# A change to a kernel

A Trainium2 kernel in raw Bass. Each change is traced through the code before it is run; then its result is given, and at the end why.

## The inputs

The reference program's inputs, by name, type and shape:

~~~text
x: float32 [6250, 256]
src: int32 [106250]
dst: int32 [106250]
edge_type_8: int32 [106250]
L0_gnn_w0: float32 [256, 256]
L0_gnn_w1: float32 [256, 256]
L1_gnn_W: float32 [8, 256, 256]
L1_gnn_attn_src: float32 [8, 32]
L1_gnn_attn_dst: float32 [8, 32]
~~~

## The kernel

This version passes the check below. Parts that the changes do not touch are left out, as marked.

~~~python
from contextlib import ExitStack
import concourse.bass as bass
from concourse import mybir
P = 128
F32 = mybir.dt.float32
BF16 = mybir.dt.bfloat16
F16 = mybir.dt.float16
I32 = mybir.dt.int32
ALU = mybir.AluOpType
ACT = mybir.ActivationFunctionType
X = mybir.AxisListType.X
BIG = 1.0e30
NO_NODE = 8191.0
LN_EPS = 1e-5
DEN_EPS = 1e-12
SLOPE = 0.2
def graph_layers(nc, x, xT, src, dst, etype, w0, w1, W, WT, attn_src, attn_dst, out):
    N, D = x.shape
    E = src.shape[0]
    R = W.shape[0]
    H, HD = attn_src.shape
    DC = D // P
    NT = -(-N // P) + 1
    NT += NT % 2
    NP_ = NT * P
    ET = -(-E // P)
    TAIL = E - (ET - 1) * P
    B = P // H
    NB = -(-(ET + NT - 2) // B)
    STEPS = B * NB
    BLK = -(-STEPS // P)
    KP = BLK * P
    FULL = (ET - 1) // P
    REST = (ET - 1) - FULL * P
    RH = R * H
    AW = D + H
    KW = 2 * P + 2
    SLOTS = B + 1
    assert D == H * HD and B * H == P
    BK = NT // 2
    SPAN = 2 * P
    KR = BLK * P
    FULLR = E // KR
    PP = 2
    TBG = PP * BLK
    TB = 2 * TBG
    NBT = -(-(-(-E // KR)) // (2 * PP))
    NG2 = 2 * NBT
    HC = P // 4
    WW = (TBG * P + BK * (2 * HC - 2)) // HC
    NPAIR = -(-BK // 2)
    HIGH = 4096
    SIDES = P // HC
    COLS = -(-((E + BK * (P - 1)) // P) // 8) * 8
# ... lines 55 to 60 stand in the diff
    GOES_AT, Q_AT = 35, 40
    assert WW <= P and COLS <= KR and OH <= 512 and E <= P * KR and NP_ * 512 < 2 ** 24
    assert WW * HC < HIGH and HIGH * HIGH <= 2 ** 24 and KR < HIGH and NPAIR <= 16
    assert OH % 4 == 0 and OH <= 512 and NT - 1 - Q_AT <= NBT // 2 and 2 * NBT * PP <= P
    def dram(name, shape, dt):
        return nc.dram_tensor(name, shape, dt, kind="Internal").ap()
    edge_rows_d = dram("edge_rows_d", [KP, 4 * P], F32)
    step_tile_d = dram("step_tile_d", [KP], I32)
    y_d = dram("y_d", [NP_, D], F32)
    ha_d = dram("ha_d", [NP_ - P, R * AW], F32)
    x1_d = dram("x1_d", [NP_, D], F32)
    kl_d = dram("kl_d", [KP * H, KW], F32)
    near_d = dram("near_d", [KP * P], BF16)
    last_d = dram("last_d", [1 + KP], F32)
    first_d = dram("first_d", [KP + 1], F32)
    whole_d = dram("whole_d", [2, KP], F32)
    level_d = dram("level_d", [KP // B, 2 * H * SLOTS], F32)
    with ExitStack() as ctx:
        def sb(name, shape, dt):
            return ctx.enter_context(nc.sbuf_tensor(name, shape, dt))
        def sem(name):
            return ctx.enter_context(nc.semaphore(name))
        nodes = sb("nodes", [P, NT * AW], F32)
        RW = 25600
        region = sb("region", [P, RW], F32)
        ZW = 4864 + NT * RH
        edge_z = sb("edge_z", [P, ZW], F32)
        type_t = sb("type_t", [P, KP], F32)
        local_t = sb("local_t", [P, KP], F32)
        idx_t = sb("idx_t", [P, KP], I32)
        ident = sb("ident", [P, P], F32)
        iota_row = sb("iota_row", [P, P], F32)
        iota_n = sb("iota_n", [P, SPAN], F32)
        pick = sb("pick", [P, H * SLOTS], F32)
        ones = sb("ones", [P, 1], F32)
        part = sb("part", [P, 1], F32)
        minus_half = sb("minus_half", [P, 2], F32)
        iota8 = sb("iota8", [P, R], F32)
        tile_row = sb("tile_row", [1, KP], I32)
        bucket_row = sb("bucket_row", [1, KR], I32)
        wab = sb("wab", [P, DC, 2 * RH], F32)
        job_row = sb("job_row", [1, 32], I32)
        ps = ctx.enter_context(nc.psum_tensor("ps", [P, 8, 512], F32))
        def view(base, at, *shape):
            n = 1
            for s in shape:
                n *= s
            v = base[:, at:at + n]
            names = "abcd"[:len(shape)]
            if len(shape) > 1:
                v = v.rearrange(f"p ({' '.join(names)}) -> p {' '.join(names)}",
                                **{k: s for k, s in zip(names, shape)})
            return v
        src_i = view(region, 0, KR).bitcast(I32)
        dst_i = view(region, KR, KR).bitcast(I32)
        loc_i = view(region, 2 * KR, KR).bitcast(I32)
        bt = view(region, 3 * KR, KR)
        v_row = view(region, 4 * KR, KR)
        q_row = view(region, 5 * KR, KR)
        inside = view(region, 6 * KR, KR)
        it_i = view(region, 8 * KR, KR).bitcast(I32)
        far = [view(region, (9 + n) * KR, KR) for n in range(2)]
        o = 11 * KR
        pair, c_row = [view(region, o + KR * n, KR) for n in range(2)]; o += 2 * KR
        pair_i, bit_i = pair.bitcast(I32), c_row.bitcast(I32)
        earlier, batch_first, batch_past = [view(region, o + P * n, P) for n in range(3)]; o += 3 * P
        before = view(region, o, BK, BK); o += BK * BK
        col_of, col_upto = [view(region, o + BLK * BK * n, BLK, BK) for n in range(2)]; o += 2 * BLK * BK
        cols_f, key, col_at, col_128, new_f, wins_to, base, rank, col_end = \
            [view(region, o + BK * n, BK) for n in range(9)]; o += 9 * BK
        cols_i = view(region, o, BK).bitcast(I32); o += BK
        ends_i = view(region, o, 2, BK).bitcast(I32); o += 2 * BK
        ends_f = view(region, o, 2, BK); o += 2 * BK
        wd = view(region, o, 2, BK); o += 2 * BK
        cnt, start = [view(region, o + 2 * NPAIR * n, NPAIR, 2) for n in range(2)]; o += 4 * NPAIR
        cnt_i = view(region, o, 2, NPAIR).bitcast(I32); o += 2 * NPAIR
        cnt_all, start_all = [view(region, o + NPAIR * n, NPAIR) for n in range(2)]; o += 2 * NPAIR
        midway = view(region, o, NPAIR); o += NPAIR
# ... lines 139 to 142 left out
        GA = o
# ... lines 144 to 147 left out
        def view16(base, at, *shape):
# ... lines 149 to 152 left out
            flat = base[:, at:at + n // 2].bitcast(F16)
# ... lines 154 to 172 left out
        at = [view16(region, GA + 2 * TB * WW + TB * HC * n, 2, TB // 2, HC, 2) for n in range(3)]
# ... lines 174 to 201 left out
        links_c = view(region, 0, 2, B)
        links_x = view(region, 2 * B, 2, H, SLOTS)
# ... lines 204 to 224 left out
        h_out = view(region, o, R, AW); o += R * AW
        h_rows = [h_out] + [view(region, o + R * AW * n, R, AW) for n in range(2)]
        assert 2 * R * AW <= 4 * D * RING
# ... lines 228 to 244 left out
        acc = view(nodes, 0, NT * AW)
        o = 0
        rows = [view(region, o + B * AW * s, B, AW) for s in range(4)]; o += 4 * B * AW
        sel = [view(region, o + 4 * P * q, 4, P) for q in range(4)]; o += 16 * P
        apart = [view(region, o + 4 * P * h, 4, P) for h in range(2)]; o += 8 * P
        near_b = [view(region, o + B * P // 2 * h, B * P // 2).bitcast(BF16) for h in range(2)]; o += B * P
        st = [view(region, o + 4 * P * q, 4, P) for q in range(4)]; o += 16 * P
        prod = view(region, o, 8, H, R); o += 8 * RH
        bsel = [view(region, o + P * h, B, H) for h in range(2)]; o += 2 * P
        tmask = [view(region, o + B * R * h, B, R) for h in range(2)]; o += 2 * B * R
        z_c = [view(region, o + P * h, B, H) for h in range(2)]; o += 2 * P
# ... lines 256 to 262 left out
        e_row = view(edge_z, o, P); o += P
# ... lines 264 to 274 left out
        fm = view(edge_z, o, H); o += H
# ... lines 276 to 289 left out
        names = """pads_set edges_in acol_in w_in iotas setup sort_ps sort_in y_ps y_done y_kept bt_made masked counted v_made
# ... lines 291 to 295 left out
            hm_made lev_ps lev_in swept picked_made fore_made drop_made carry_kept peaked shifted factors fm_made fm_ps
            scaled exps w_turned w_ready aparts sel_made acc_zero msgs segs added den_made rden_made res_made sum_made
            x2_ps fin_made""".split()
        (pads_set, edges_in, acol_in, w_in, iotas, setup, sort_ps, sort_in, y_ps, y_done, y_kept, bt_made, masked,
# ... lines 300 to 305 left out
         picked_made, fore_made, drop_made, carry_kept, peaked, shifted, factors, fm_made, fm_ps, scaled, exps,
         w_turned, w_ready, aparts, sel_made, acc_zero, msgs, segs, added, den_made, rden_made, res_made, sum_made,
# ... lines 308 to 319 left out
        ds = bass.ds
# ... lines 321 to 345 left out
        AT = {"pads": 0, "wab": 1, "rows": 3, "firsts": 4, "tiles": 5, "gather": 19, "local": 22, "turn": 22, "edges": 26,
# ... lines 347 to 360 left out
        def _(v):
# ... lines 362 to 377 left out
            do(v.tensor_scalar(ident[:, :], iota_row[:, :], part[:, 0:1], None, ALU.is_equal))
# ... lines 379 to 417 left out
            for h in range(H // DC):
                do(v.tensor_scalar(hsel[:, h:h + 1], part[:, 0:1], float(HD * h), None, ALU.is_ge))
                do(v.tensor_scalar(tmp4[:, h:h + 1], part[:, 0:1], float(HD * (h + 1)), None, ALU.is_lt))
# ... lines 421 to 430 left out
            each = ones[:, 0:1].to_broadcast([P, BK])
# ... lines 432 to 436 left out
            do(v.tensor_tensor(before, key.unsqueeze(1).to_broadcast([P, BK, BK]),
                               key.unsqueeze(2).to_broadcast([P, BK, BK]), ALU.is_lt))
            do(v.tensor_reduce(rank, before, X, ALU.add))
            do(v.tensor_tensor(before, before, cols_f.unsqueeze(1).to_broadcast([P, BK, BK]), ALU.mult))
# ... lines 441 to 464 left out
            for t in range(NPAIR):
# ... lines 466 to 469 left out
                v.tensor_tensor_scan(ranks[t % 2], ones[:, 0:1].to_broadcast([P, KR]), masks[t], start_all[:, t:t + 1],
# ... lines 471 to 473 left out
                if t == 1:
                    v.tensor_tensor(jumps, iota_row[:, 0:WW].unsqueeze(2).to_broadcast([P, WW, BK]),
                                    wd[:, 0, :].unsqueeze(1).to_broadcast([P, WW, BK]), ALU.is_ge).then_inc(goes_made, 1)
# ... lines 477 to 498 left out
            do(v.tensor_tensor(sides[0:WW, :, :, :],
                               side_f[0:WW, 0:NG2 * PP:PP].unsqueeze(2).unsqueeze(3).to_broadcast([WW, NG2, 2, SIDES]),
                               iota_row[0:WW, 0:SIDES].unsqueeze(1).unsqueeze(1).to_broadcast([WW, NG2, 2, SIDES]),
# ... lines 502 to 511 left out
            def rows_of(row, k, n):
                return row[:, TB * k:TB * k + TB].rearrange("p (t b) -> p t b", b=2).unsqueeze(2).to_broadcast([P, TB // 2, n, 2])
            def grid(row, n):
                return row.unsqueeze(1).to_broadcast([P, TB // 2, n, 2])
            def places_of(k):
                v.tensor_tensor(same[k % 2], grid(grid_p, HC), rows_of(p_h, k, HC), ALU.is_equal).then_inc(at_made, 1)
            def values_of(k):
# ... lines 519 to 521 left out
                v.tensor_tensor(at[k % 3][:, 0, :, :, :], same[k % 2], rows_of(v_high, k, HC), ALU.mult).then_inc(at_filled, 1)
                v.tensor_tensor(at[k % 3][:, 1, :, :, :], same[k % 2], rows_of(v_low, k, HC), ALU.mult).then_inc(at_filled, 1)
# ... lines 524 to 533 left out
            def halves_of(k):
# ... lines 535 to 537 left out
                v.tensor_tensor(halves[k % 2][0:WW, :, :, :].rearrange("p s v (h n) -> p (s v) h n", h=SIDES),
                                ps[0:WW, 2 + k % 2, 0:4 * HC].rearrange("p (a n) -> p a n", a=4).unsqueeze(2)
                                .to_broadcast([WW, 4, SIDES, HC]),
                                sides[0:WW, 2 * k:2 * k + 2, :, :].rearrange("p s v h -> p (s v) h").unsqueeze(3)
                                .to_broadcast([WW, 4, SIDES, HC]),
                                ALU.mult).then_inc(halves_made, 1)
            places_of(0)
            for k in range(NBT):
# ... lines 546 to 553 left out
                if k == 1:
                    do(v.tensor_tensor(col_of, col_at.unsqueeze(1).to_broadcast([P, BLK, BK]),
                                       kf[:, 0:BLK].unsqueeze(2).to_broadcast([P, BLK, BK]), ALU.is_le))
                    do(v.tensor_tensor(col_upto, col_end.unsqueeze(1).to_broadcast([P, BLK, BK]),
                                       kf[:, 0:BLK].unsqueeze(2).to_broadcast([P, BLK, BK]), ALU.is_gt))
                    do(v.tensor_tensor(col_of, col_of, col_upto, ALU.mult))
                    do(v.tensor_tensor(col_of, col_of, iota_row[:, 0:BK].unsqueeze(1).to_broadcast([P, BLK, BK]), ALU.mult))
                    do(v.tensor_reduce(b_f[:, 0:BLK], col_of, X, ALU.add))
                    SU["bucket"] = n[0]
                if k == 3:
                    do(v.tensor_tensor(before[0:1, :, :], rank[0:1, :].unsqueeze(1).to_broadcast([1, BK, BK]),
                                       iota_row[0:1, 0:BK].unsqueeze(2).to_broadcast([1, BK, BK]), ALU.is_equal))
                    do(v.tensor_tensor(before[0:1, :, :], before[0:1, :, :],
                                       iota_row[0:1, 0:BK].unsqueeze(1).to_broadcast([1, BK, BK]), ALU.mult))
# ... lines 568 to 580 left out
            def edge_rows():
# ... lines 582 to 587 left out
                SU["rows"] = n[0]
# ... lines 589 to 628 left out
            def borders():
# ... lines 630 to 632 left out
                do(v.tensor_tensor(lead, dm[:, :, 1:P + 1], dm[:, :, 0:1].to_broadcast([P, BLK, P]), ALU.is_equal))
# ... lines 634 to 651 left out
            def link_rows():
                NBX = KP // B
# ... lines 654 to 656 left out
                v.tensor_copy(links_x[0:NBX, 0, :, 1:SLOTS],
                              links_c[0:NBX, 0, :].unsqueeze(1).to_broadcast([NBX, H, B])).then_inc(links_made, 1)
                v.tensor_copy(links_x[0:NBX, 1, :, 0:B],
                              links_c[0:NBX, 1, :].unsqueeze(1).to_broadcast([NBX, H, B])).then_inc(links_made, 1)
# ... lines 661 to 663 left out
            def add_columns(g, bucket):
                for u in range(4):
# ... lines 666 to 669 left out
                    into = sums0[:, ds(bucket[u] * (2 * D), 2 * D)]
                    v.tensor_tensor(into, ps[:, u, :], into, ALU.add).then_inc(added0, 1)
            def node_sums(t, at_bucket):
# ... lines 673 to 678 left out
                v.scalar_tensor_tensor(out=x1, in0=sums0[:, ds(at_bucket * (2 * D), 2 * D)].rearrange("p (t n) -> p t n", t=2),
                                       scalar=0.0, in1=x_two[par], op0=ALU.max, op1=ALU.add).then_inc(relu_made, 1)
                v.wait_ge(relu_made, t + 1)
                for h in range(2):
                    v.bn_stats(stats[h][:, :], x1[:, h, :]).then_inc(stats_made, 1)
                for h in range(2):
                    v.wait_ge(stats_made, 2 * t + h + 1)
                    v.sem_inc(stats_seen, 1)
                    v.bn_aggr(moments[par][:, h, :], stats[h][:, :]).then_inc(aggr_made, 1)
                v.wait_ge(aggr_made, 2 * t + 2)
                v.tensor_scalar(veps[par][:, :], moments[par][:, :, 1], LN_EPS, None, ALU.add).then_inc(veps_made, 1)
            def normalise(t):
                par = t % 2
                v.wait_ge(rstd_made, t + 1)
                if t >= 2:
                    v.wait_ge(xt_ps, t - 1)
                    v.wait_ge(x1_kept[par], 16 * (t // 2))
                for h in range(2):
                    v.tensor_scalar(xn[par][:, h, :], tmp[par][:, h, :], moments[par][:, h, 0:1],
                                    rstd[par][:, h:h + 1], ALU.subtract, ALU.mult).then_inc(xn_made, 1)
            pad_rows()
            v.wait_ge(jobs_made, 1)
            job_regs = [v.alloc_register(f"sum_job{k}") for k in range(BK - 1)]
            v.load(job_regs, job_row[0:1, 0:BK - 1])
            jobs = [v.snap(r, min_val=0, max_val=BK - 2) for r in job_regs] + [BK - 1]
            for g in range(NG + LATE):
                if g < NG:
                    if g % 4 == 0:
                        some = min(16, COLS - 4 * g)
                        v.load(bucket_regs[0:some], bucket_row[0:1, 4 * g:4 * g + some])
                        bucket = [v.snap(r, min_val=0, max_val=BK - 1) for r in bucket_regs[0:some]]
                    add_columns(g, bucket[4 * (g % 4):4 * (g % 4) + 4])
                if g == AT["rows"]:
                    edge_rows()
                if g == AT["tiles"]:
                    step_tiles()
                if AT["tiles"] < g <= AT["tiles"] + BLK:
                    step_tiles_of(g - AT["tiles"] - 1)
                if g == AT["local"]:
                    step_places()
                if AT["turn"] < g <= AT["turn"] + 2 * BLK and (g - AT["turn"]) % 2 == 0:
                    turned_places((g - AT["turn"]) // 2 - 1)
                if g == AT["edges"]:
                    edge_features()
                if g == AT["borders"]:
                    borders()
                if g == AT["whole"]:
                    whole_steps()
                if g == AT["links"]:
                    link_rows()
                for t in range(BK):
                    if g == done_at(t) + 1:
                        node_sums(t, jobs[t])
                    if g == done_at(t) + 8:
                        normalise(t)
            v.memset(acc, 0.0).then_inc(acc_zero, 1)
            v.wait_ge(h_stored, 16 * (NT - 1))
            for h in range(2):
                v.wait_ge(x1_kept[h], 16 * ((ITN + 1 - h) // 2))
            v.memset(back, 0.0)
            v.memset(lev, 0.0).then_inc(begun, 1)
            v.wait_ge(begun, 1)
            v.wait_ge(acc_zero, 1)
            v.sem_inc(peaked, 2)
            v.sem_inc(added, 4)
            v.sem_inc(carry_kept, 1)
            v.sem_inc(sum_made, 2)
            def mask(b):
                v.tensor_tensor(tmask[b % 2], type_t[:, ds(B * b, B)].unsqueeze(2).to_broadcast([P, B, R]),
                                iota8[:, :].unsqueeze(1).to_broadcast([P, B, R]), ALU.is_equal).then_inc(mask_made, 1)
            def select(b, half):
                v.wait_ge(mask_made, b + 1)
                v.wait_ge(b_made, 4 * b + 2 * half + 2)
                if b + half:
                    v.wait_ge(bsel_made, 2 * b + half)
                v.tensor_tensor(prod, ps[:, 5 + half, :].rearrange("p (u h r) -> p u h r", u=8, h=H),
                                tmask[b % 2][:, 8 * half:8 * half + 8, :].unsqueeze(2).to_broadcast([P, 8, H, R]),
                                ALU.mult).then_inc(prod_made, 1)
            def selected(b, half):
                v.wait_ge(prod_made, 2 * b + half + 1)
# ... lines 759 to 772 stand in the diff
                v.wait_ge(segs, at + 65)
# ... lines 774 to 786 stand in the diff
                                       in1=sums_at, op0=ALU.add, op1=ALU.mult).then_inc(scaled, 1)
                v.scalar_tensor_tensor(out=den_at, in0=by, scalar=1.0, in1=den_at,
                                       op0=ALU.add, op1=ALU.mult).then_inc(scaled, 1)
            tile_regs = [v.alloc_register(f"sum_tile{k}") for k in range(B)]
            def tiles_of(b, half):
                regs = tile_regs[8 * half:8 * half + 8]
                v.load(regs, tile_row[0:1, ds(B * b + 8 * half, 8)])
                return [v.snap(r, min_val=0, max_val=NT - 1) for r in regs]
            halves_at = {}
            def batch(i):
                h = i % 2
                p, c, a, o = is_batch(i + 1), is_batch(i), is_batch(i - 1), is_batch(i - 2)
                links_at = links[h]
                carry = lev[:, 0, :, 0]
                ends = [fore.rearrange("p h k -> p (h k)"), back[:, 1:H * SLOTS + 1]]
                old = halves_at[i - 2, 1] if o else None
                def pick_end(n):
                    v.tensor_tensor_reduce(out=picked[n], in0=ends[n], in1=pick[:, :], scale=1.0, scalar=0.0,
                                           op0=ALU.mult, op1=ALU.add,
                                           accum_out=inits[:, n:n + 1]).then_inc(picked_made, 1)
                if c:
                    for q in range(4):
                        v.wait_ge(gath[i % 4][q], 64 * (i // 4 + 1))
                    v.wait_ge(bsel_made, 2 * i + 2)
                    v.tensor_tensor(z_c[h], rows[i % 4][:, :, D:AW], bsel[h], ALU.add).then_inc(z_made, 1)
                    v.wait_ge(z_made, i + 1)
                    v.scalar_tensor_tensor(out=z_c[h], in0=z_c[h], scalar=SLOPE, in1=z_c[h],
                                           op0=ALU.mult, op1=ALU.max).then_inc(zl_made, 1)
                if o:
                    add_sum(i - 2, 2, 0, old[0])
                    add_sum(i - 2, 2, 1, old[1])
                if a:
                    halves_at[i - 1, 0] = tiles_of(i - 1, 0)
                if o:
                    add_sum(i - 2, 2, 2, old[2])
                if is_batch(i + 2):
                    mask(i + 2)
# ... lines 824 to 829 stand in the diff
                    select(i + 1, 0)
                if o:
                    add_sum(i - 2, 3, 0, old[4])
                if p:
                    selected(i + 1, 0)
                if o:
# ... lines 836 to 842 stand in the diff
                    v.wait_ge(turned, i + 1)
                    v.wait_ge(kl_in[h], 16 * (i // 2 + 1))
                    v.tensor_tensor_scan(run, kl[h][:, 0:P], scores, 0.0, ALU.mult, ALU.max).then_inc(run_made, 1)
                if o:
                    add_sum(i - 2, 3, 3, old[7])
                if c:
                    v.tensor_tensor_reduce(out=led, in0=kl[h][:, P + 2:KW], in1=scores, scale=1.0, scalar=0.0,
                                           op0=ALU.mult, op1=ALU.max, accum_out=hm).then_inc(hm_made, 1)
                if a:
                    rescale(i - 1, halves_at[i - 1, 0][0])
                    weigh(i - 1, 1)
                    halves_at[i - 1, 1] = tiles_of(i - 1, 1)
                    add_sum(i - 1, 0, 0, halves_at[i - 1, 0][0])
                if p:
                    select(i + 1, 1)
                if a:
                    add_sum(i - 1, 0, 1, halves_at[i - 1, 0][1])
                if p:
                    selected(i + 1, 1)
                if c:
                    v.wait_ge(lev_ps, i + 1)
                    v.tensor_copy(lev[:, 0, :, 1:SLOTS], levels[:, 0, :, :]).then_inc(lev_in, 1)
                    v.tensor_copy(lev[:, 1, :, 0:B], levels[:, 1, :, :]).then_inc(lev_in, 1)
                if a:
                    add_sum(i - 1, 0, 2, halves_at[i - 1, 0][2])
                if c:
                    v.wait_ge(lev_in, 2 * i + 2)
                    v.wait_ge(carry_kept, i + 1)
                    v.wait_ge(links_in[h], 16 * (i // 2 + 1))
                    v.tensor_tensor_scan(fore.rearrange("p h k -> p (h k)"), links_at[:, 0, :], lev_A, 0.0,
                                         ALU.mult, ALU.max).then_inc(swept, 1)
                if a:
                    add_sum(i - 1, 0, 3, halves_at[i - 1, 0][3])
                if c:
                    v.tensor_tensor_scan(back[:, 0:H * SLOTS][:, ::-1], links_at[:, 1, :][:, ::-1], lev_H[:, ::-1], 0.0,
                                         ALU.mult, ALU.max).then_inc(swept, 1)
                if a:
                    weigh(i - 1, 2)
                    add_sum(i - 1, 1, 0, halves_at[i - 1, 0][4])
                if c:
                    v.wait_ge(swept, 2 * i + 2)
                    pick_end(0)
                if a:
                    add_sum(i - 1, 1, 1, halves_at[i - 1, 0][5])
                if c:
                    pick_end(1)
                    v.tensor_tensor(top, carry, back[:, 0:H * SLOTS].rearrange("p (h k) -> p h k", h=H)[:, :, 0],
                                    ALU.max).then_inc(drop_made, 1)
                if a:
                    add_sum(i - 1, 1, 2, halves_at[i - 1, 0][6])
                    weigh(i - 1, 3)
                if c:
                    v.wait_ge(picked_made, 2 * i + 2)
                    v.tensor_tensor_scan(peak, kl[h][:, 0:P], scores, inits[:, 0:1], ALU.mult,
                                         ALU.max).then_inc(fore_made, 1)
                    v.wait_ge(drop_made, 2 * i + 1)
                    v.tensor_tensor(drop, carry, top, ALU.subtract).then_inc(drop_made, 1)
                if a:
                    add_sum(i - 1, 1, 3, halves_at[i - 1, 0][7])
                if c:
                    v.wait_ge(fore_made, i + 1)
                    v.tensor_tensor_scan(peak[:, ::-1], kl[h][:, 1:P + 1][:, ::-1], peak[:, ::-1], inits[:, 1:2],
                                         ALU.mult, ALU.max).then_inc(peaked, 1)
                    v.wait_ge(drop_made, 2 * i + 2)
                    v.tensor_copy(carry, fore[:, :, B]).then_inc(carry_kept, 1)
                    v.wait_ge(peaked, i + 3)
                    v.tensor_tensor(s_row[h], scores, peak, ALU.subtract).then_inc(shifted, 1)
            in_batches(batch)
            v.wait_ge(added, STEPS + 4)
            every = acc.rearrange("p (t n) -> p t n", n=AW)
            v.tensor_scalar(den, every[:, :, D:AW], DEN_EPS, None, ALU.add).then_inc(den_made, 1)
            v.wait_ge(den_made, 1)
            v.reciprocal(rden, den).then_inc(rden_made, 1)
            v.wait_ge(rden_made, 1)
            def mean_values(it):
                if it >= 8 and it % 2 == 0:
                    v.wait_ge(x2_ps, it // 2 - 3)
                elif it >= 8:
                    v.wait_ge(fin_made, 2 * it - 14)
                v.tensor_tensor(res[it % 8].rearrange("p t (h d) -> p t h d", h=H),
                                every[:, 2 * it:2 * it + 2, 0:D].rearrange("p t (h d) -> p t h d", h=H),
                                rden[:, 2 * it:2 * it + 2, :].unsqueeze(3).to_broadcast([P, 2, H, HD]),
# ... lines 925 to 953 left out
        def _(sp):
# ... lines 955 to 998 left out
            def store_rows():
                sp.wait_ge(setup, SU["rows"])
# ... lines 1001 to 1025 left out
            def store_links():
# ... lines 1027 to 1031 left out
                for n in range(2):
                    sp.dma_start(links_c[0:KP // B, n, :],
                                 whole_d[n, :].rearrange("(b k) -> b k", k=B)).then_inc(links_io, 16)
# ... lines 1035 to 1037 left out
            def store_levels():
                sp.wait_ge(links_made, 3)
                sp.dma_start(level_d.rearrange("b n -> b n"),
                             links_x[0:KP // B, :, :, :].rearrange("p a h k -> p (a h k)")).then_inc(links_io, 16)
            def load_nodes(t):
# ... lines 1043 to 1045 left out
                if t < BK - 1:
                    sp.dma_start(x_two[par], x[ds(jobs[t] * (2 * P), 2 * P), :]
# ... lines 1048 to 1050 left out
            def keep_nodes(t):
                par = t % 2
                sp.wait_ge(xn_made, 2 * t + 2)
                sp.dma_start(x1_d[ds(jobs[t] * (2 * P), 2 * P), :].rearrange("(t p) n -> p t n", p=P),
                             xn[par]).then_inc(x1_kept[par], 16)
            assert BK == ITN and (2 * ITN - 1) * P > N - P and N <= (2 * ITN - 1) * P
            for c in range(NG + LATE):
                if c == AT["rows"]:
# ... lines 1059 to 1080 left out
            def load_places(b, par):
                sp.dma_start(near_b[par], near_d[ds(B * P * b, B * P)].partition_broadcast(P)).then_inc(near_in[par], 16)
            def load_steps(b, par):
                sp.wait_ge(peaked, b + 1)
                sp.dma_start(kl[par], kl_d[ds(P * b, P), :]).then_inc(kl_in[par], 16)
                sp.dma_start(links[par].rearrange("p a n -> p (a n)"),
                             level_d[ds(b, 1), :].rearrange("a n -> (a n)").partition_broadcast(P)).then_inc(links_in[par], 16)
# ... lines 1088 to 1096 left out
            def load_x1(it):
# ... lines 1098 to 1103 left out
                sp.dma_start(x1_back[it % 8], x1_d[ds(2 * it * P, 2 * P), :]
                             .rearrange("(t p) n -> p t n", p=P)).then_inc(x1_in[it % 8], 16)
            def store_out(it):
                for h in range(2):
                    sp.wait_ge(fin_made, 2 * it + h + 1)
                    sp.dma_start(out[ds((2 * it + h) * P, P), :], fin[2 * (it % 4) + h]).then_inc(stored[it % 4], 16)
# ... lines 1110 to 1121 left out
        def _(g):
# ... lines 1123 to 1142 left out
            g.tensor_tensor(jumps, jumps, wd[:, 1, :].unsqueeze(1).to_broadcast([P, WW, BK]), ALU.mult).then_inc(goes_made, 1)
# ... lines 1144 to 1163 left out
            ha_rows = ha_d.rearrange("n (r w) -> (n r) w", w=AW)
            def gather(b, s):
                for q in range(4):
                    g.wait_ge(segs, B * b + 4 * q + 4)
                    g.sem_inc(pool_turns, 1)
                    for u in range(4):
                        k = 4 * q + u
                        g.indirect_dma_start(rows[s][:, k, :], None, ha_rows,
                                             bass.IndirectOffsetOnAxis(ap=idx_t[:, B * b + k:B * b + k + 1], axis=0),
# ... lines 1173 to 1190 left out
        def _(a):
# ... lines 1192 to 1225 left out
            a.copy(grid_p, iota_row[:, 0:HC].unsqueeze(2).to_broadcast([P, HC, 2])).then_inc(grids_made, 1)
            a.copy(grid_w, iota_row[:, 0:WW].unsqueeze(2).to_broadcast([P, WW, 2])).then_inc(grids_made, 1)
# ... lines 1228 to 1292 left out
            def copy_unit(t, n, h, q):
# ... lines 1294 to 1304 left out
                elif 2 * t + h < NT - 1:
                    a.copy(b_sb[:, ds(jobs[t] * (2 * RH) + h * RH, RH)], ps[:, bank, RH:2 * RH])
                    a.copy(own[:, :, D:AW],
# ... lines 1308 to 1311 left out
                    a.dma_start(ha_d[ds(jobs[t] * (2 * P) + h * P, P), :],
                                own.rearrange("p r w -> p (r w)")).then_inc(h_stored, 16)
                else:
                    a.copy(b_sb[:, ds(jobs[t] * (2 * RH) + h * RH, RH)], ps[:, bank, RH:2 * RH]).then_inc(unit_copied, 1)
# ... lines 1316 to 1341 left out
            def distances(b, q):
                for u in range(4):
                    last = a.activation(apart[q % 2][:, u, :], iota_row[:, :], ACT.Abs,
                                        bias=local_t[:, ds(B * b + 4 * q + u, 1)], scale=-1.0)
                last.then_inc(aparts, 1)
            def one_hots(b, q):
                a.wait_ge(aparts, 4 * b + q + 1)
                a.wait_ge(segs, B * b + 4 * q + 52)
                a.activation(sel[q].rearrange("p u e -> p (u e)"), apart[q % 2].rearrange("p u e -> p (u e)"), ACT.Relu,
                             bias=ones[:, 0:1], scale=-1.0).then_inc(sel_made, 1)
            def batch(i):
# ... lines 1353 to 1375 left out
                if c:
# ... lines 1377 to 1379 left out
                    a.activation(e_row, s_row[h], ACT.Exp).then_inc(exps, 1)
# ... lines 1381 to 1392 left out
        def _(t):
            def turn_rows(row, bank):
                for b in range(BLK):
                    mm = t.transpose(ps[:, bank + b // 4, (b % 4) * P:(b % 4) * P + P], row[:, b * P:b * P + P], ident[:, :])
# ... lines 1397 to 1411 left out
            for n, lhsT in enumerate((earlier, batch_first, batch_past, ones[:, 0:1].to_broadcast([P, P]))):
# ... lines 1413 to 1417 left out
            for tile in range(EARLY, Q_AT + 1):
                products(tile)
                if tile == GOES_AT:
                    t.wait_ge(goes_made, 3)
                    t.transpose(ps[0:WW, 7, P:2 * P], goes_row, ident[:, :]).then_inc(sort_ps, 1)
# ... lines 1423 to 1425 left out
            def move(k):
# ... lines 1427 to 1432 left out
                for j in range(TB):
                    mm = t.matmul(ps[0:WW, 2 + k % 2, j // TBG * 2 * HC:j // TBG * 2 * HC + 2 * HC],
                                  lhsT=win[k % 4][:, j, :] if on_scalar(k) else win[k % 4][:, j // 2, :, j % 2],
                                  rhs=at[k % 3][:, :, j // 2, :, j % 2],
# ... lines 1437 to 1448 left out
            for k in range(NBT):
# ... lines 1450 to 1454 left out
                if k == 1:
                    t.wait_ge(setup, SU["bucket"])
                    t.wait_ge(sort_in, IN["q"])
                    for b in range(BLK):
                        mm = t.matmul(ps[0:1, 6 + b // 4, (b % 4) * P:(b % 4) * P + P], lhsT=b_f[:, b:b + 1], rhs=ident[:, :],
# ... lines 1460 to 1484 left out
            def first_edges():
                t.wait_ge(setup, SU["firsts"])
                t.wait_ge(sort_in, IN["wab"])
                for b in range(BLK):
                    mm = t.matmul(ps[:, 6 + b // 4, (b % 4) * P:(b % 4) * P + P], lhsT=cf[:, b:b + 1].to_broadcast([P, P]),
                                  rhs=ident[:, :], start=True, stop=True)
                mm.then_inc(firsts_made, 1)
            def turn_tables(b):
                t.wait_ge(setup, SU["local"])
                if b >= 1:
                    t.wait_ge(tables_out, b)
                    t.wait_ge(local_out, b)
                for n in range(2):
                    t.transpose(ps[:, 6, n * P:n * P + P], step_f[:, b, (n + 2) * P:(n + 3) * P], ident[:, :])
                t.transpose(ps[:, 6, 2 * P:3 * P], step_local[:, b, :], ident[:, :]).then_inc(tables_ps, 1)
            def turn_nodes(job):
                par = job % 2
                t.wait_ge(xn_made, 2 * job + 2)
                if job:
                    t.wait_ge(xts_made, job)
                for h in range(2):
                    for c in range(DC):
                        mm = t.transpose(ps[:, 7, (h * DC + c) * P:(h * DC + c + 1) * P],
                                         xn[par][:, h, c * P:(c + 1) * P], ident[:, :])
                mm.then_inc(xt_ps, 1)
            def table_unit(job, n, h, q):
                par = job % 2
                t.wait_ge(xts_made, job + 1)
                if n >= 2:
                    t.wait_ge(unit_copied, n - 1)
                for c in range(DC):
                    if q < 4:
                        mm = t.matmul(ps[:, 4 + n % 2, :], lhsT=xts[par][:, h, c, :],
                                      rhs=wT_sb[:, c, 512 * q:512 * q + 512], start=(c == 0), stop=(c == DC - 1))
                    else:
                        mm = t.matmul(ps[:, 4 + n % 2, 0:2 * RH], lhsT=xts[par][:, h, c, :], rhs=wab[:, c, :],
                                      start=(c == 0), stop=(c == DC - 1))
                mm.then_inc(unit_made, 1)
            t.wait_ge(wT_in, 16)
            unit = 0
            for c in range(NG + LATE):
                if c < NG:
                    sum_columns(c)
                if c == AT["wab"]:
                    small_weights()
                if c == AT["firsts"]:
                    first_edges()
                if AT["turn"] < c <= AT["turn"] + 2 * BLK and (c - AT["turn"]) % 2 == 1:
                    turn_tables((c - AT["turn"]) // 2)
                for job in range(BK):
                    if c == turn_at(job):
                        turn_nodes(job)
                    for k, (h, q) in enumerate(units_of(job)):
                        if c == unit_at(job, k):
                            table_unit(job, unit, h, q)
                            unit += 1
            assert unit == NU
            t.wait_ge(tables_out, BLK)
            t.wait_ge(local_out, BLK)
            t.wait_ge(steps_stored, 32)
            t.wait_ge(added0, COLS)
            t.wait_ge(unit_copied, NU)
            t.wait_ge(begun, 1)
            t.sem_inc(segs, 64)
            tile_regs = [t.alloc_register(f"score_tile{k}") for k in range(B)]
            def tiles_of(b, half):
                regs = tile_regs[8 * half:8 * half + 8]
                t.load(regs, tile_row[0:1, ds(B * b + 8 * half, 8)])
                return [t.snap(r, min_val=0, max_val=NT - 1) for r in regs]
            def destination_scores(b, q):
                t.wait_ge(st_made, 4 * b + q + 1)
                if b and q % 2 == 0:
                    t.wait_ge(prod_made, 2 * b - 1 + q // 2)
                tile = halves_at[b, q // 2][4 * (q % 2):4 * (q % 2) + 4]
                for u in range(4):
                    at_col = RH * (4 * (q % 2) + u)
                    mm = t.matmul(ps[:, 5 + q // 2, at_col:at_col + RH], lhsT=st[q][:, u, :],
                                  rhs=b_sb[:, ds(tile[u] * RH, RH)], start=True, stop=True)
                mm.then_inc(b_made, 1)
# ... lines 1564 to 1579 stand in the diff
                h = i % 2
                p, c, a, o, ahead = is_batch(i + 1), is_batch(i), is_batch(i - 1), is_batch(i - 2), is_batch(i + 2)
                if p:
# ... lines 1583 to 1596 stand in the diff
                    factor_rows(i - 1)
                    sum_edges(i - 1, 0)
                if c:
                    t.wait_ge(run_made, i + 1)
                    t.wait_ge(hm_made, i + 1)
                    for n, col in enumerate((run[:, P - 1:P], hm)):
                        mm = t.matmul(ps[:, 7, (n + 2) * P:(n + 3) * P], lhsT=col.to_broadcast([P, P]), rhs=ident[:, :],
                                      start=True, stop=True)
                    mm.then_inc(lev_ps, 1)
                if ahead:
                    halves_at[i + 2, 0] = tiles_of(i + 2, 0)
                    destination_scores(i + 2, 0)
                if a:
                    sum_edges(i - 1, 1)
                if ahead:
                    destination_scores(i + 2, 1)
                if a:
                    sum_edges(i - 1, 2)
                if ahead:
                    halves_at[i + 2, 1] = tiles_of(i + 2, 1)
            in_batches(batch)
            t.wait_ge(added, STEPS + 4)
            def residual_sums(it):
                bank = it // 2 % 4
                if it >= 8:
                    t.wait_ge(fin_made, 2 * (it - 8) + 2)
                t.wait_ge(x1_in[it % 8], 16 * (it // 8 + 1))
                t.matmul(ps[:, bank, :], lhsT=ident[:, :], rhs=x1_back[it % 8].rearrange("p t n -> p (t n)"), start=True, stop=False)
                t.wait_ge(res_made, it + 1)
                t.matmul(ps[:, bank, :], lhsT=ident[:, :], rhs=res[it % 8].rearrange("p t n -> p (t n)"),
                         start=False, stop=True).then_inc(x2_ps, 1)
            for it in range(0, ITN, 2):
                residual_sums(it)
def kernel(x, src, dst, edge_type_8, L0_gnn_w0, L0_gnn_w1, L1_gnn_W, L1_gnn_attn_src, L1_gnn_attn_dst):
    import numpy as np
    import concourse.bacc as bacc
    from concourse.bass_utils import run_bass_kernel_spmd
    x, W = np.asarray(x), np.asarray(L1_gnn_W)
    n, d = x.shape
    r = W.shape[0]
    arrays = {
        "x": x, "xT": np.ascontiguousarray(x.T),
        "src": np.asarray(src), "dst": np.asarray(dst), "etype": np.asarray(edge_type_8),
        "w0": np.asarray(L0_gnn_w0), "w1": np.asarray(L0_gnn_w1),
        "W": W, "WT": np.ascontiguousarray(W.transpose(2, 0, 1).reshape(d, r * d)),
        "attn_src": np.asarray(L1_gnn_attn_src), "attn_dst": np.asarray(L1_gnn_attn_dst),
    }
    nc = bacc.Bacc("TRN2", target_bir_lowering=False, num_devices=1)
    aps = {k: nc.dram_tensor(k + "_in", a.shape, mybir.dt.from_np(a.dtype), kind="ExternalInput").ap()
           for k, a in arrays.items()}
    out = nc.dram_tensor("out", (n, d), F32, kind="ExternalOutput").ap()
    graph_layers(nc, out=out, **aps)
    r = run_bass_kernel_spmd(nc, [{k + "_in": a for k, a in arrays.items()}], core_ids=[0])
    return r.results[0]["out"]
~~~

## The check

Each version is built for the chip and then run in the instruction-level simulator with its race detector on. The run must end, and the outputs must be finite and agree with the reference within bounds. A version can fail by a data race, a semaphore race, a deadlock, NaN or inf, wrong values, a read of memory that it has not written, or a refusal by the build. The simulator fills memory that was never written with NaN and refuses most reads of bytes that still belong to an earlier tile. The race detector takes semaphore waits and drains, with what follows from them, as order. Queue order serves between TensorE's matmuls and transposes, except in the row-tile case below; on another engine it does not order a compute instruction's write after an earlier compute instruction's read, whatever the distance. It also counts as data races, when nothing orders them, two engines on one PSUM bank and 32-partition quadrant, reads included; two matmuls from different row tiles of one tiling mode into one bank and quadrant; and two Pool instructions in which different Q7 cores both read or both write the same 16 partitions, the cores being counted from each operand's start partition. A wait on an engine's compute instruction covers its earlier compute instructions. Most reads of SBUF or PSUM bytes last written under another tensor's name are refused, padding included.

## Change 1, to the kernel above

~~~diff
--- before.py
+++ after.py
@@ -55,6 +55,7 @@
     NG = COLS // 4
     RING = 5
     SEL = 3
+    SLOT = 5
     OH = COLS // 2
     MASKED = 9
     EARLY = 6
@@ -759,14 +760,14 @@
                 v.tensor_reduce(bsel[b % 2][:, 8 * half:8 * half + 8, :], prod, X, ALU.add).then_inc(bsel_made, 1)
             scores = ps[:, 7, 0:P]
             levels = ps[:, 7, 2 * P:4 * P].rearrange("p (a k h) -> p a h k", a=2, h=H)
-            w_turn = ps[:, 4, 0:P].rearrange("p (k h) -> p k h", k=B)
+            w_turn = ps[:, 7, P:2 * P].rearrange("p (k h) -> p k h", k=B)
             def weigh(b, q):
                 s = b % 4
                 if q == 0:
-                    v.wait_ge(w_turned, b + 1)
+                    v.wait_ge(w_ready, b + 1)
                 v.tensor_tensor(rows[s][:, 4 * q:4 * q + 4, 0:D].rearrange("p u (h d) -> p u h d", h=H),
                                 rows[s][:, 4 * q:4 * q + 4, 0:D].rearrange("p u (h d) -> p u h d", h=H),
-                                w_turn[:, 4 * q:4 * q + 4, :].unsqueeze(3).to_broadcast([P, 4, H, HD]),
+                                rows[s][:, 4 * q:4 * q + 4, D:AW].unsqueeze(3).to_broadcast([P, 4, H, HD]),
                                 ALU.mult).then_inc(msgs, 1)
             def add_sum(b, q, u, tile):
                 at = B * b + 4 * q + u
@@ -774,13 +775,13 @@
                 v.wait_ge(added, at + 4)
                 if q == 0 and u == 0:
                     v.wait_ge(scaled, 2 * b + 2)
-                v.tensor_tensor(acc[:, ds(tile * AW, AW)], ps[:, u, 0:AW], acc[:, ds(tile * AW, AW)],
+                v.tensor_tensor(acc[:, ds(tile * AW, AW)], ps[:, at % SLOT, 0:AW], acc[:, ds(tile * AW, AW)],
                                 ALU.add).then_inc(added, 1)
             def rescale(b, tile):
                 v.wait_ge(fm_ps, b + 1)
                 v.wait_ge(segs, B * b + 65)
                 v.wait_ge(added, B * b + 4)
-                by = ps[:, 0, AW:AW + H]
+                by = ps[:, B * b % SLOT, AW:AW + H]
                 sums_at = acc[:, ds(tile * AW, D)].rearrange("p (h d) -> p h d", h=H)
                 den_at = acc[:, ds(tile * AW + D, H)]
                 v.scalar_tensor_tensor(out=sums_at, in0=by.unsqueeze(2).to_broadcast([P, H, HD]), scalar=1.0,
@@ -824,6 +825,8 @@
                 if o:
                     add_sum(i - 2, 2, 3, old[3])
                 if a:
+                    v.wait_ge(w_turned, i)
+                    v.tensor_copy(rows[(i - 1) % 4][:, :, D:AW], w_turn).then_inc(w_ready, 1)
                     v.wait_ge(factors, i)
                     v.tensor_scalar(fm, factor, 1.0, ident[:, 0:1], ALU.subtract, ALU.mult).then_inc(fm_made, 1)
                 if p:
@@ -836,7 +839,6 @@
                     add_sum(i - 2, 3, 1, old[5])
                 if a:
                     weigh(i - 1, 0)
-                    v.tensor_copy(rows[(i - 1) % 4][:, :, D:AW], w_turn).then_inc(w_ready, 1)
                 if o:
                     add_sum(i - 2, 3, 2, old[6])
                 if c:
@@ -1564,16 +1566,17 @@
             def factor_rows(b):
                 t.wait_ge(fm_made, b + 1)
                 t.wait_ge(sel_made, 4 * b + 1)
-                t.wait_ge(added, B * b + 1)
-                t.matmul(ps[:, 0, AW:AW + H], lhsT=sel[0][:, 0, :], rhs=fm, start=True, stop=True).then_inc(fm_ps, 1)
+                if b:
+                    t.wait_ge(added, B * b - SLOT + 5)
+                t.matmul(ps[:, B * b % SLOT, AW:AW + H], lhsT=sel[0][:, 0, :], rhs=fm, start=True, stop=True).then_inc(fm_ps, 1)
             def sum_edges(b, q):
-                if q == 0:
-                    t.wait_ge(w_ready, b + 1)
                 t.wait_ge(msgs, 4 * b + q + 1)
                 t.wait_ge(sel_made, 4 * b + q + 1)
                 for u in range(4):
-                    t.wait_ge(added, B * b + 4 * q + u + 1)
-                    t.matmul(ps[:, u, 0:AW], lhsT=sel[q][:, u, :], rhs=rows[b % 4][:, 4 * q + u, :],
+                    at = B * b + 4 * q + u
+                    if at >= SLOT:
+                        t.wait_ge(added, at - SLOT + 5)
+                    t.matmul(ps[:, at % SLOT, 0:AW], lhsT=sel[q][:, u, :], rhs=rows[b % 4][:, 4 * q + u, :],
                              start=True, stop=True).then_inc(segs, 1)
             halves_at = {}
             def batch(i):
@@ -1583,14 +1586,14 @@
                     destination_scores(i + 1, 2)
                 if a:
                     t.wait_ge(exps, i)
-                    if i >= 2:
-                        t.wait_ge(msgs, 4 * i - 4)
-                    t.transpose(ps[:, 4, 0:P], e_row, ident[:, :]).then_inc(w_turned, 1)
+                    t.transpose(ps[:, 7, P:2 * P], e_row, ident[:, :]).then_inc(w_turned, 1)
+                if o:
+                    sum_edges(i - 2, 3)
                 if c:
                     t.wait_ge(zl_made, i + 1)
+                    if a:
+                        t.wait_ge(w_ready, i)
                     t.transpose(ps[:, 7, 0:P], z_c[h].rearrange("p k h -> p (k h)"), ident[:, :]).then_inc(turned, 1)
-                if o:
-                    sum_edges(i - 2, 3)
                 if p:
                     destination_scores(i + 1, 3)
                 if a:
~~~

### Trace

1. Hunks, in order.
 - `SLOT = 5` is a new constant.
 - `w_turn` moves from bank 4, columns 0:P, to bank 7, columns P:2P. `weigh` waits `w_ready` and multiplies by `rows[s][..., D:AW]` in SBUF.
 - `add_sum` reads bank `at % 5` instead of bank `u`; `rescale` reads its `by` column from bank `B*b % 5`.
 - The Vector batch moves the copy of `w_turn` into `rows` ahead of the `factors` wait, behind `w_turned >= i`.
 - `factor_rows` and `sum_edges` use the five-bank ring with `added` waits; the `w_ready` wait at `q == 0` goes.
 - The TensorE batch drops the `msgs` wait before the `e_row` transpose, moves `sum_edges(i - 2, 3)` ahead of the `z_c` transpose, and gives that transpose a `w_ready >= i` wait.

2. Ring arithmetic. `v.sem_inc(added, 4)` starts the count at 4, so add number k brings it to k+5. The matmul of step `at` overwrites the bank of step at-5, whose add gives `added = at`. The wait is `at - SLOT + 5 = at`, which is exact. At at=5 it waits for 5, so add 0 has read bank 0. At at=100 it waits for 100, so add 95 is done. Steps 0 to 4 have no wait. Who used banks 0 to 4 before? Banks 0 to 3 held column sums, closed by `t.wait_ge(added0, COLS)`; bank 4 held table units, closed by `t.wait_ge(unit_copied, NU)`.

3. Reader side. `add_sum` waits `segs >= at + 65`. With the start of 64, that means matmul `at` has completed. The matmuls and adds both walk `at` in order, so `ps[:, at % SLOT, ...]` names the same bank on both sides. The index is a Python number: `i` is used in `rows[i % 4]` and in dictionary keys.

4. Can `by` be overwritten, or the bank be touched by both engines? For b=1, B=16: `factor_rows(1)` waits `added >= 16`, so add 11 is done, the last reader of bank 16%5=1. The matmul of step 16 then writes columns 0:AW of that bank on the same queue; both use `start=True` on disjoint columns, and clearing bits leaves the data. Vector's `rescale` waits `fm_ps` and `segs >= 81`, when both matmuls are finished. The next write to bank 1 is step 21, waiting `added >= 21`, the count after add 16. Vector issues add 16 after `rescale`, and it also waits `scaled >= 2*b + 2`. Closed. For b=0 there is no wait, and bank 0 is free by step 2.

5. Bank 7 now carries scores, weights and levels. The Trainium skill's PSUM page counts any two engines in one bank and quadrant as a collision, even on disjoint columns, so every access needs order.
 - The `e_row` transpose in batch i waits `exps >= i`. That exp consumes `s_row` of batch i-1, produced by the subtract `scores - peak`, the last Vector access to bank 7 in batch i-1. The Scalar wait on `shifted` is in left-out lines, but that data dependence is not part of the change.
 - Vector then reads `w_turn` after `w_turned >= i`. TensorE's next operations are `sum_edges(i - 2, 3)` in banks 0 to 4, then the `z_c` transpose, which waits `w_ready >= i`, the copy's own increment.
 - The level matmuls wait `run_made` and `hm_made`, so the scans over `scores` are over. Vector reads levels only after `lev_ps`.
 - After that TensorE leaves bank 7 alone until the next `e_row` transpose.

6. First and last trips. At i=0 `a` is false: only the `z_c` transpose and levels run. At i=1 the `e_row` transpose waits `exps >= 1`, the copy raises `w_ready` to 1, and the `z_c` transpose waits for 1. At i=NB, `c` is false: the transpose and copy of batch NB-1 run, with no later bank 7 write in the loop. The residual matmuls use banks 0 to 3 after `added >= STEPS + 4`, which all adds supply.

7. Removed waits. The `msgs >= 4*i - 4` wait protected the old readers of `w_turn`, the four `weigh` calls and the copy. The only reader now is the copy; the copy for batch i-2 is waited for at the `z_c` transpose of batch i-1, earlier on TensorE's queue. The dropped `w_ready` wait in `sum_edges` protected `rows[..., D:AW]`. Each `weigh` follows a completed `w_ready` wait on Vector, and `msgs` follows `weigh`, so `msgs >= 4*b + q + 1` carries the copy with it.

8. Write after read on `rows[(i - 1) % 4][:, :, D:AW]`. The earlier reader is the `z_c` add in batch i-1, and Vector waited `z_made >= i` there. Queue order alone is not needed. The gather reuses the slot after `segs`, hence after the matmuls that follow `weigh`. Shapes agree: `w_turn` is [P, B, H], and AW-D is H. The product in `weigh` takes two SBUF inputs starting at the same partition, which is legal.

9. Could the new Vector wait `w_turned >= i` deadlock? Before it Vector needs adds (i-2, 2, 0..3), whose matmuls are at the end of TensorE's batch i-1. TensorE needs `destination_scores(i + 1, 2)`: `prod_made >= 2i+2`, raised by `select(i, 1)` in Vector's batch i-1. It also needs `exps >= i`, fed by the end of Vector's batch i-1. In the old order add (i-2, 3, 0) already stood behind the same transpose through TensorE's queue. The new wait comes earlier by `fm`, `select(i+1, 0)` and their neighbours; no printed producer of `w_turned` needs those. The producers of `st` and the order of Scalar's batch are left out.

10. Could the moved `sum_edges(i - 2, 3)` block the `z_c` transpose? Take i=2: steps 12 to 15 wait `added` 12 to 15, adds 7 to 10. Add 7 is in Vector's batch 1; adds 8 to 10 stand at the front of batch 2, before the copy, and need only matmuls 8 to 10, already issued. Its `msgs` come from `weigh(0, 3)` in batch 1. The transpose then waits `w_ready >= 2`, which needs no later TensorE work.

11. The rest of TensorE's batch. `sum_edges(i - 1, 0)` needs adds up to (i-2, 3, 2), which Vector does before its `turned` wait. `sum_edges(i - 1, 1)` needs adds from (i-2, 3, 3) to (i-1, 0, 2). `sum_edges(i - 1, 2)` needs adds (i-1, 0, 3) to (i-1, 1, 2). Each precedes, on Vector, anything that waits for those matmuls. `run_made` and `hm_made` come before `rescale`, so the level matmuls do not wait behind it. No cycle appears.

12. Weighing. The riskiest new access is the weight transpose and its copy in bank 7, between score reads; `t.wait_ge(w_ready, i)` closes the far side and `t.wait_ge(exps, i)` the near one. The ring waits are exact and the arithmetic is unchanged. What remains is unseen order on Scalar and Pool. The forecast is that the version passes.

Verdict before the run: it passes the check (chance of passing: 87 in 100).

### Result

The version passed the check. It also gave the right result on a Trainium2 chip.

## Why change 1 passed

A near version failed with a data race:

~~~text
PsumBankConflict: PSUM bank conflict (core 0): DVE READ(ps) and the earlier PE WRITE(ps) both use PSUM bank 7, partitions 0-31, and nothing orders them: the earlier instruction is PE instruction #3619 and engine DVE is only synchronized with PE instructions through #3618.
Prior Instruction I-40533 :  PE Matmult wait:S[zl_made]>=2 out=[dt.float32@ps_set+3584:[[4096, 128], [1, 128]]] in=[dt.float32@ident_set:[[128, 128], [1, 128]], dt.float32@region_set+25216:[[25600, 128], [1, 128]]] start_tensor_calc=True stop_tensor_calc=True is_transpose=True tile_size=(128, 128) tile_position=(0, 0)  update:S[turned]++1
[cut]
~~~

From that version to this one (the hunks that bear on the fault; 2 others are left out):

~~~diff
--- before.py
+++ after.py
@@ -765,8 +765,8 @@
                 s = b % 4
                 if q == 0:
-                    v.wait_ge(w_turned, b + 1)
+                    v.wait_ge(w_ready, b + 1)
                 v.tensor_tensor(rows[s][:, 4 * q:4 * q + 4, 0:D].rearrange("p u (h d) -> p u h d", h=H),
                                 rows[s][:, 4 * q:4 * q + 4, 0:D].rearrange("p u (h d) -> p u h d", h=H),
-                                w_turn[:, 4 * q:4 * q + 4, :].unsqueeze(3).to_broadcast([P, 4, H, HD]),
+                                rows[s][:, 4 * q:4 * q + 4, D:AW].unsqueeze(3).to_broadcast([P, 4, H, HD]),
                                 ALU.mult).then_inc(msgs, 1)
             def add_sum(b, q, u, tile):
@@ -825,4 +826,6 @@
                     add_sum(i - 2, 2, 3, old[3])
                 if a:
+                    v.wait_ge(w_turned, i)
+                    v.tensor_copy(rows[(i - 1) % 4][:, :, D:AW], w_turn).then_inc(w_ready, 1)
                     v.wait_ge(factors, i)
                     v.tensor_scalar(fm, factor, 1.0, ident[:, 0:1], ALU.subtract, ALU.mult).then_inc(fm_made, 1)
@@ -837,5 +840,4 @@
                 if a:
                     weigh(i - 1, 0)
-                    v.tensor_copy(rows[(i - 1) % 4][:, :, D:AW], w_turn).then_inc(w_ready, 1)
                 if o:
                     add_sum(i - 2, 3, 2, old[6])
@@ -1585,12 +1587,12 @@
                 if a:
                     t.wait_ge(exps, i)
-                    if i >= 2:
-                        t.wait_ge(msgs, 4 * i - 4)
                     t.transpose(ps[:, 7, P:2 * P], e_row, ident[:, :]).then_inc(w_turned, 1)
+                if o:
+                    sum_edges(i - 2, 3)
                 if c:
                     t.wait_ge(zl_made, i + 1)
+                    if a:
+                        t.wait_ge(w_ready, i)
                     t.transpose(ps[:, 7, 0:P], z_c[h].rearrange("p k h -> p (k h)"), ident[:, :]).then_inc(turned, 1)
-                if o:
-                    sum_edges(i - 2, 3)
                 if p:
                     destination_scores(i + 1, 3)
~~~

The weakest place is bank 7, where this change puts the turned weights beside `scores` and `levels`. The Trainium skill's PSUM page says two engines in one bank and quadrant collide even on disjoint columns, so TensorE's next write there and Vector's last read of `w_turn` need an order between them.

Two edits secure that. `weigh` now reads `rows[s][:, 4 * q:4 * q + 4, D:AW]` in SBUF, so the copy is the only PSUM reader of the weights. The `z_c` transpose, the next bank 7 write, waits `t.wait_ge(w_ready, i)`, raised by that copy. The near side, the `e_row` transpose's own write, is held by `t.wait_ge(exps, i)`, through the exp's dependence on the last read of `scores`; the Scalar wait is left out.

The near version lacked both edits. Its PE write waits `S[zl_made]>=2` at offset 3584 = 7 × 512: the `z_c` transpose of batch 1. Vector was synchronized only through #3618, likely the `e_row` transpose that raises `w_turned`; the write is #3619. The Vector read is cut from the message; likely it is `weigh(0, 0)`, which waited only `w_turned`. Its copy also came after that `weigh`, and the transpose waited for neither.

The trace in hindsight. The forecast was right. Step 5 decided it, with step 7: the copy's `w_ready` increment gates the `z_c` transpose. One claim in step 5 is false: after `run_made` and `hm_made`, "the scans over `scores` are over". The `peak` scan and the subtract still read `scores` later; they are safe because Vector has by then waited `lev_ps`, and TensorE writes bank 7 next only behind `exps`. The ring counts recount correctly: add 95 gives 100, and 16 % 5 = 1. Step 5's Scalar wait on `shifted`, and step 9's `st` producers and Scalar order, rested on left-out lines. The pass settles the deadlock doubts of steps 9 to 11 for this build and the checked order in the simulator; the chip run separately shows a right result.

To carry over. When a PSUM value moves into a bank that other work shares, list every later reader of that value on the second engine and check that each is ordered against every later write to any column of that bank and quadrant: the write waits for the reader or, where the write leaves the value's own columns alone, the reader waits for the write.
